# A change to a kernel

A Trainium2 kernel in Tile. Each change is traced through the code before it is run; then its result is given, and at the end why.

## The kernel

This version passes the check below.

~~~python
import math
from contextlib import ExitStack
import concourse.bass as bass
import concourse.tile as tile
from concourse import mybir
from concourse.masks import make_identity
from concourse._compat import with_exitstack
F32 = mybir.dt.float32
AF = mybir.ActivationFunctionType
ALU = mybir.AluOpType
AX = mybir.AxisListType
PSUM = bass.MemoryType.PSUM
P = 128
EPS = 1e-5
@with_exitstack
def tile_perceiver_layer(
    ctx: ExitStack,
    tc: tile.TileContext,
    x: bass.AP,
    context: bass.AP,
    wqT: bass.AP,
    bq: bass.AP,
    wk: bass.AP,
    bk: bass.AP,
    wvT: bass.AP,
    bv: bass.AP,
    woT: bass.AP,
    bo: bass.AP,
    wlT: bass.AP,
    wrT: bass.AP,
    att_l: bass.AP,
    att_r: bass.AP,
    wfT: bass.AP,
    ln_gamma: bass.AP,
    ln_beta: bass.AP,
    router_wT: bass.AP,
    router_b: bass.AP,
    w1: bass.AP,
    b1: bass.AP,
    w2: bass.AP,
    b2: bass.AP,
    out: bass.AP,
):
    nc = tc.nc
    B, T, D = x.shape
    S = context.shape[1]
    NT = B * T
    NTT = NT // P
    ND = D // P
    H = 8
    HD = D // H
    E = b2.shape[0]
    NP1 = w1.shape[1]
    NP2 = w2.shape[1]
    SB = 512
    NSB = -(-S // SB)
    SCALE = 1.0 / math.sqrt(D / 16)
    xf = x.flatten_outer_dims()
    outf = out.flatten_outer_dims()
    const = ctx.enter_context(tc.tile_pool(name="const", bufs=1))
    stream = ctx.enter_context(tc.tile_pool(name="stream", bufs=2))
    small = ctx.enter_context(tc.tile_pool(name="small", bufs=4))
    work = ctx.enter_context(tc.tile_pool(name="work", bufs=2))
    ident = const.tile([P, P], F32, name="ident")
    make_identity(nc, ident)
    eps = const.tile([P, 1], F32, name="eps")
    nc.vector.memset(eps, EPS)
    xs = const.tile([P, NTT, D], F32, name="xs")
    nc.sync.dma_start(out=xs, in_=xf.rearrange("(t p) d -> p t d", p=P))
    def load_cols(src, name):
        t = const.tile([P, src.shape[1]], F32, name=name)
        nc.scalar.dma_start(out=t, in_=src)
        return t
    def load_rows(src, name):
        t = const.tile([P, src.shape[0]], F32, name=name)
        nc.scalar.dma_start(out=t, in_=src.partition_broadcast(P))
        return t
    bq_sb = load_cols(bq, "bq_sb")
    bk_sb = load_cols(bk, "bk_sb")
    bv_sb = load_cols(bv, "bv_sb")
    b1_sb = load_cols(b1, "b1_sb")
    bo_sb = load_rows(bo, "bo_sb")
    gamma_sb = load_rows(ln_gamma, "gamma_sb")
    beta_sb = load_rows(ln_beta, "beta_sb")
    attl_sb = load_rows(att_l, "attl_sb")
    attr_sb = load_rows(att_r, "attr_sb")
    rb_sb = load_rows(router_b, "rb_sb")
    b2_sb = const.tile([E, D], F32, name="b2_sb")
    nc.scalar.dma_start(out=b2_sb, in_=b2)
    rw_sb = const.tile([P, ND, E], F32, name="rw_sb")
    nc.scalar.dma_start(out=rw_sb, in_=router_wT)
    same = const.tile([P, P], F32, name="same")
    nc.gpsimd.memset(same, 0.0)
    for i in range(P // T):
        nc.gpsimd.memset(same[i * T : (i + 1) * T, i * T : (i + 1) * T], 1.0)
    stacked = const.tile([P, T], F32, name="stacked")
    nc.vector.tensor_tensor(stacked, ident[:, 0:T], ident[:, T : 2 * T], ALU.add)
    before = const.tile([P, E, E], F32, name="before")
    nc.gpsimd.memset(before, 0.0)
    for e in range(1, E):
        nc.gpsimd.memset(before[:, e, 0:e], 1.0)
    hT = const.tile([P, ND, NT], F32, name="hT")
    gates = const.tile([P, NTT, E], F32, name="gates")
    def layernorm(dst, src):
        stats = small.tile([P, 6], F32, tag="stats", name="stats")
        mv = small.tile([P, 2], F32, tag="mv", name="mv")
        rstd = small.tile([P, 1], F32, tag="rstd", name="rstd")
        nc.vector.bn_stats(out=stats, in_=src)
        nc.vector.bn_aggr(out=mv, in_=stats)
        nc.scalar.activation(rstd, mv[:, 1:2], AF.Sqrt, bias=eps)
        nc.vector.reciprocal(rstd, rstd)
        nc.vector.tensor_scalar(dst, src, mv[:, 0:1], rstd, ALU.subtract, ALU.mult)
    with ExitStack() as attn:
        wpool = attn.enter_context(tc.tile_pool(name="wpool", bufs=3))
        ps = attn.enter_context(tc.tile_pool(name="ps", bufs=2, space=PSUM))
        def load_weight(src, eng):
            t = wpool.tile([P, ND, D], F32, tag="w", name="w")
            eng.dma_start(out=t, in_=src.rearrange("(k p) e -> p k e", p=P))
            return t
        def transpose_tile(dst, src, t):
            tr = ps.tile([P, ND, P], F32, tag="tr", name="tr")
            for k in range(ND):
                nc.tensor.transpose(tr[:, k, :], src[:, k * P : (k + 1) * P], ident)
            nc.vector.tensor_copy(dst[:, :, t * P : (t + 1) * P], tr)
        def project_T(dst, w, src, bias):
            for m in range(ND):
                mm = ps.tile([P, NT], F32, tag="mm", name="mm", bufs=3)
                for k in range(ND):
                    nc.tensor.matmul(
                        mm,
                        w[:, k, m * P : (m + 1) * P],
                        src[:, k, :],
                        start=(k == 0),
                        stop=(k == ND - 1),
                    )
                if bias is None:
                    nc.vector.tensor_copy(dst[:, m, :], mm)
                else:
                    nc.scalar.activation(
                        dst[:, m, :], mm, AF.Identity, bias=bias[:, m : m + 1]
                    )
        def project(w, src, t):
            mm = ps.tile([P, D], F32, tag="mm", name="mm", bufs=3)
            for k in range(ND):
                nc.tensor.matmul(
                    mm,
                    src[:, k, t * P : (t + 1) * P],
                    w[:, k, :],
                    start=(k == 0),
                    stop=(k == ND - 1),
                )
            return mm
        with ExitStack() as cross:
            cpool = cross.enter_context(tc.tile_pool(name="cpool", bufs=8))
            tpool = cross.enter_context(tc.tile_pool(name="tpool", bufs=2))
            one = cross.enter_context(tc.tile_pool(name="one", bufs=1))
            wq_sb = load_weight(wqT, nc.sync)
            wk_sb = load_weight(wk, nc.sync)
            wv_sb = load_weight(wvT, nc.gpsimd)
            wo_sb = load_weight(woT, nc.gpsimd)
            for t in range(NTT):
                xn = work.tile([P, D], F32, tag="xn", name="xn")
                layernorm(xn, xs[:, t, :])
                transpose_tile(hT, xn, t)
            qT = one.tile([P, ND, NT], F32, tag="qT", name="qT")
            project_T(qT, wq_sb, hT, bq_sb)
            qkT = one.tile([P, ND, NT], F32, tag="qkT", name="qkT")
            project_T(qkT, wk_sb, qT, None)
            qb = one.tile([P, NTT], F32, tag="qb", name="qb")
            qb_ps = ps.tile([P, NTT], F32, tag="sc", name="qb_ps")
            for t in range(NTT):
                for k in range(ND):
                    nc.tensor.matmul(
                        qb_ps[:, t : t + 1],
                        qT[:, k, t * P : (t + 1) * P],
                        bk_sb[:, k : k + 1],
                        start=(k == 0),
                        stop=(k == ND - 1),
                    )
            nc.vector.tensor_scalar(qb, qb_ps, SCALE, None, ALU.mult)
            for t in range(NTT):
                cs = {}
                for j in range(NSB):
                    n = min(SB, S - j * SB)
                    for i in range(2):
                        src = context[2 * t + i, j * SB : j * SB + n, :]
                        if n == SB:
                            c = cpool.tile([P, SB // P, D], F32, tag="c", name="c")
                            nc.sync.dma_start(
                                out=c, in_=src.rearrange("(c p) d -> p c d", p=P)
                            )
                        else:
                            assert n <= P
                            c = cpool.tile([P, 1, D], F32, tag="cl", name="cl", bufs=3)
                            nc.sync.dma_start(out=c[:n, 0, :], in_=src)
                        cs[j, i] = c
                sc = one.tile([P, S], F32, tag="sc", name="sc")
                mx = small.tile([P, NSB], F32, tag="mx", name="mx")
                for j in range(NSB):
                    n = min(SB, S - j * SB)
                    cT = []
                    for i in range(2):
                        ct = tpool.tile([P, ND, SB], F32, tag="cT", name="cT")
                        for k in range(ND):
                            tr = ps.tile([P, SB], F32, tag="tr", name="tr")
                            for c in range(-(-n // P)):
                                w = min(P, n - c * P)
                                nc.tensor.transpose(
                                    tr[:, c * P : c * P + w],
                                    cs[j, i][:w, c, k * P : (k + 1) * P],
                                    ident[:w, :w],
                                )
                            if k % 2:
                                nc.scalar.copy(ct[:, k, :n], tr[:, :n])
                            else:
                                nc.vector.tensor_copy(ct[:, k, :n], tr[:, :n])
                        cT.append(ct)
                    sc_ps = ps.tile([P, SB], F32, tag="sc", name="sc_ps")
                    for k in range(ND):
                        for i in range(2):
                            r = t * P + i * T
                            nc.tensor.matmul(
                                sc_ps[i * T : (i + 1) * T, :n],
                                qkT[:, k, r : r + T],
                                cT[i][:, k, :n],
                                start=(k == 0),
                                stop=(k == ND - 1),
                            )
                    blk = sc[:, j * SB : j * SB + n]
                    nc.scalar.activation(
                        blk, sc_ps[:, :n], AF.Identity, bias=qb[:, t : t + 1], scale=SCALE
                    )
                    nc.vector.tensor_reduce(mx[:, j : j + 1], blk, AX.X, ALU.max)
                nmax = small.tile([P, 1], F32, tag="nmax", name="nmax")
                nc.vector.tensor_reduce(nmax, mx, AX.X, ALU.max, negate=True)
                ssum = small.tile([P, 1], F32, tag="ssum", name="ssum")
                nc.scalar.activation(sc, sc, AF.Exp, bias=nmax, accum_out=ssum)
                rsum = small.tile([P, 1], F32, tag="rsum", name="rsum")
                nc.vector.reciprocal(rsum, ssum)
                av = ps.tile([P, D], F32, tag="mm", name="av", bufs=3)
                for j in range(NSB):
                    n = min(SB, S - j * SB)
                    nch = -(-n // P)
                    tr = ps.tile([P, SB // P, P], F32, tag="tr", name="tr")
                    for c in range(nch):
                        w = min(P, n - c * P)
                        s0 = j * SB + c * P
                        nc.tensor.transpose(tr[:w, c, :], sc[:, s0 : s0 + w], ident)
                    pT = tpool.tile([P, SB // P, P], F32, tag="pT", name="pT")
                    w = min(P, n)
                    nc.vector.tensor_copy(pT[:w, :nch, :], tr[:w, :nch, :])
                    for c in range(nch):
                        for i in range(2):
                            nc.tensor.matmul(
                                av[i * T : (i + 1) * T, :],
                                pT[:w, c, i * T : (i + 1) * T],
                                cs[j, i][:w, c, :],
                                start=(j == 0 and c == 0),
                                stop=(j == NSB - 1 and c == nch - 1),
                            )
                avg = work.tile([P, D], F32, tag="xn", name="avg")
                nc.vector.tensor_scalar(avg, av, rsum, None, ALU.mult)
                transpose_tile(hT, avg, t)
            vT = one.tile([P, ND, NT], F32, tag="qT", name="vT")
            project_T(vT, wv_sb, hT, bv_sb)
            for t in range(NTT):
                mm = project(wo_sb, vT, t)
                nc.gpsimd.tensor_tensor(xs[:, t, :], xs[:, t, :], bo_sb, ALU.add)
                nc.vector.tensor_tensor(xs[:, t, :], mm, xs[:, t, :], ALU.add)
        with ExitStack() as selfa:
            one = selfa.enter_context(tc.tile_pool(name="selfone", bufs=1))
            wide = selfa.enter_context(tc.tile_pool(name="wide", bufs=2))
            probs = [one.tile([P, H, P], F32, tag=f"probs{i}", name=f"probs{i}") for i in range(2)]
            for pr in probs:
                nc.gpsimd.memset(pr, 0.0)
            wl_sb = load_weight(wlT, nc.gpsimd)
            wr_sb = load_weight(wrT, nc.gpsimd)
            wf_sb = load_weight(wfT, nc.gpsimd)
            hs = one.tile([P, NTT, D], F32, tag="hs", name="hs")
            for t in range(NTT):
                layernorm(hs[:, t, :], xs[:, t, :])
                transpose_tile(hT, hs[:, t, :], t)
            def half_score(dst, f, att):
                lk = wide.tile([P, H, HD], F32, tag="lk", name="lk")
                nc.vector.scalar_tensor_tensor(lk, f, 0.01, f, ALU.mult, ALU.max)
                nc.vector.tensor_tensor(
                    lk, lk, att.unsqueeze(1).to_broadcast([P, H, HD]), ALU.mult
                )
                nc.vector.tensor_reduce(dst, lk, AX.X, ALU.add)
            def per_head(a):
                return a.unsqueeze(2).to_broadcast([a.shape[0], H, T])
            for t in range(NTT):
                fl = wide.tile([P, H, HD], F32, tag="fl", name="fl")
                fr = wide.tile([P, H, HD], F32, tag="fr", name="fr")
                nc.scalar.copy(fl.rearrange("p h d -> p (h d)"), project(wl_sb, hT, t))
                nc.scalar.copy(fr.rearrange("p h d -> p (h d)"), project(wr_sb, hT, t))
                sl = small.tile([P, H], F32, tag="sl", name="sl")
                sr = small.tile([P, H], F32, tag="sr", name="sr")
                half_score(sl, fl, attl_sb)
                half_score(sr, fr, attr_sb)
                dg = wide.tile([P, H, T], F32, tag="dg", name="dg")
                nc.vector.tensor_tensor(
                    dg,
                    stacked.unsqueeze(1).to_broadcast([P, H, T]),
                    per_head(sr),
                    ALU.mult,
                )
                srb = ps.tile([P, H, T], F32, tag="sc", name="srb")
                nc.tensor.matmul(srb, same, dg, start=True, stop=True)
                score = wide.tile([P, H, T], F32, tag="score", name="score")
                nc.vector.tensor_tensor(score, srb, per_head(sl), ALU.add)
                mx = small.tile([P, H], F32, tag="mxh", name="mxh")
                nc.vector.tensor_reduce(mx, score, AX.X, ALU.max)
                nc.vector.tensor_tensor(score, score, per_head(mx), ALU.subtract)
                nc.scalar.activation(score, score, AF.Exp)
                ssum = small.tile([P, H], F32, tag="sumh", name="sumh")
                nc.vector.tensor_reduce(ssum, score, AX.X, ALU.add)
                nc.vector.reciprocal(ssum, ssum)
                pr = probs[t % 2]
                for i in range(P // T):
                    r = slice(i * T, (i + 1) * T)
                    nc.vector.tensor_tensor(
                        pr[r, :, i * T : (i + 1) * T],
                        score[r],
                        per_head(ssum[r, :]),
                        ALU.mult,
                    )
                prT = wide.tile([P, H, P], F32, tag="prT", name="prT")
                for g in range(2):
                    tr = ps.tile([P, H // 2, P], F32, tag="tr", name="tr")
                    for c in range(H // 2):
                        nc.tensor.transpose(tr[:, c, :], pr[:, g * (H // 2) + c, :], ident)
                    nc.scalar.copy(prT[:, g * (H // 2) : (g + 1) * (H // 2), :], tr)
                sa_ps = ps.tile([P, ND, P], F32, tag="mm", name="sa_ps", bufs=3)
                for h in range(H):
                    r = (h % 2) * HD
                    nc.tensor.matmul(
                        sa_ps[r : r + HD, h // 2, :],
                        fr[:, h, :],
                        prT[:, h, :],
                        start=True,
                        stop=True,
                    )
                saT = wide.tile([P, ND, P], F32, tag="saT", name="saT")
                nc.scalar.copy(saT, sa_ps)
                y = wide.tile([P, D], F32, tag="y", name="y")
                nc.vector.tensor_tensor(y, project(wf_sb, saT, 0), hs[:, t, :], ALU.add)
                layernorm(y, y)
                nc.gpsimd.tensor_tensor(y, y, gamma_sb, ALU.mult)
                nc.gpsimd.tensor_tensor(y, y, beta_sb, ALU.add)
                nc.vector.tensor_tensor(xs[:, t, :], xs[:, t, :], y, ALU.add)
            for t in range(NTT):
                xn = work.tile([P, D], F32, tag="xn", name="xn")
                layernorm(xn, xs[:, t, :])
                transpose_tile(hT, xn, t)
            lg_ps = ps.tile([P, NTT, E], F32, tag="sc", name="lg_ps")
            for t in range(NTT):
                for k in range(ND):
                    nc.tensor.matmul(
                        lg_ps[:, t, :],
                        hT[:, k, t * P : (t + 1) * P],
                        rw_sb[:, k, :],
                        start=(k == 0),
                        stop=(k == ND - 1),
                    )
            lg = one.tile([P, NTT, E], F32, tag="lg", name="lg")
            nc.vector.tensor_tensor(
                lg, lg_ps, rb_sb.unsqueeze(1).to_broadcast([P, NTT, E]), ALU.add
            )
            rank = one.tile([P, NTT, E], F32, tag="rank", name="rank")
            full = [P, NTT, E, E]
            above = one.tile(full, F32, tag="above", name="above")
            equal = one.tile(full, F32, tag="equal", name="equal")
            other = lg.unsqueeze(2).to_broadcast(full)
            mine = lg.unsqueeze(3).to_broadcast(full)
            nc.vector.tensor_tensor(above, other, mine, ALU.is_gt)
            nc.vector.tensor_tensor(equal, other, mine, ALU.is_equal)
            nc.vector.tensor_tensor(
                equal, equal, before.unsqueeze(1).to_broadcast(full), ALU.mult
            )
            nc.vector.tensor_tensor(above, above, equal, ALU.add)
            nc.vector.tensor_reduce(rank, above, AX.X, ALU.add)
            top = one.tile([P, NTT], F32, tag="top", name="top")
            nc.vector.tensor_reduce(top, lg, AX.X, ALU.max)
            nc.vector.tensor_tensor(
                lg, lg, top.unsqueeze(2).to_broadcast([P, NTT, E]), ALU.subtract
            )
            nc.scalar.activation(lg, lg, AF.Exp)
            nc.vector.scalar_tensor_tensor(lg, rank, 1.5, lg, ALU.is_lt, ALU.mult)
            nc.vector.tensor_reduce(top, lg, AX.X, ALU.add)
            nc.vector.reciprocal(top, top)
            nc.vector.tensor_tensor(
                gates, lg, top.unsqueeze(2).to_broadcast([P, NTT, E]), ALU.mult
            )
            tr = ps.tile([P, NT], F32, tag="tr", name="tr")
            for t in range(NTT):
                nc.tensor.transpose(tr[:E, t * P : (t + 1) * P], gates[:, t, :], ident)
            gatesT = one.tile([E, NT], F32, tag="gatesT", name="gatesT")
            nc.vector.tensor_copy(gatesT, tr[:E, :])
            for t in range(NTT):
                mm = ps.tile([P, D], F32, tag="mm", name="mm", bufs=3)
                nc.tensor.matmul(
                    mm, gatesT[:, t * P : (t + 1) * P], b2_sb, start=True, stop=True
                )
                nc.vector.tensor_tensor(xs[:, t, :], mm, xs[:, t, :], ALU.add)
    with ExitStack() as ffn:
        gpool = ffn.enter_context(tc.tile_pool(name="gpool", bufs=12))
        hps = ffn.enter_context(tc.tile_pool(name="hps", bufs=2, space=PSUM))
        ops = ffn.enter_context(tc.tile_pool(name="ops", bufs=1, space=PSUM))
        PC = w1.shape[4] // (2 * ND * P)
        NC1 = NP1 * PC
        NC2 = NC1 // NP2
        for e in range(E):
            gs = []
            for i in range(NP1):
                w1_sb = stream.tile([P, ND, 2, PC * P], F32, tag="w1", name="w1_sb")
                nc.sync.dma_start(out=w1_sb.rearrange("p a b c -> p (a b c)"), in_=w1[e, i, :, 0, :])
                g = gpool.tile([P, PC, NT], F32, tag="g", name="g")
                for c in range(PC):
                    hp = []
                    for half in range(2):
                        h = hps.tile([P, NT], F32, tag=f"h{half}", name=f"h{half}")
                        for k in range(ND):
                            nc.tensor.matmul(
                                h,
                                w1_sb[:, k, half, c * P : (c + 1) * P],
                                hT[:, k, :],
                                start=(k == 0),
                                stop=(k == ND - 1),
                            )
                        hp.append(h)
                    col = e * 2 * NC1 + i * PC + c
                    nc.scalar.activation(
                        g[:, c, :], hp[0], AF.Silu, bias=b1_sb[:, col : col + 1]
                    )
                    nc.vector.scalar_tensor_tensor(
                        g[:, c, :],
                        hp[1],
                        b1_sb[:, col + NC1 : col + NC1 + 1],
                        g[:, c, :],
                        ALU.add,
                        ALU.mult,
                    )
                gs.append(g)
            os = [ops.tile([P, D], F32, tag=f"o{t}", name=f"o{t}") for t in range(NTT)]
            for i in range(NP2):
                w2_sb = stream.tile([P, NC2, D], F32, tag="w2", name="w2_sb")
                nc.sync.dma_start(out=w2_sb, in_=w2[e, i])
                for c in range(NC2):
                    n = i * NC2 + c
                    for t in range(NTT):
                        nc.tensor.matmul(
                            os[t],
                            gs[n // PC][:, n % PC, t * P : (t + 1) * P],
                            w2_sb[:, c, :],
                            start=(n == 0),
                            stop=(n == NC1 - 1),
                        )
            for t in range(NTT):
                nc.vector.scalar_tensor_tensor(
                    xs[:, t, :],
                    os[t],
                    gates[:, t, e : e + 1],
                    xs[:, t, :],
                    ALU.mult,
                    ALU.add,
                )
                if e == E - 1:
                    nc.sync.dma_start(out=outf[t * P : (t + 1) * P, :], in_=xs[:, t, :])
def _layout(v):
    import numpy as np
    a = {k: np.asarray(x) for k, x in v.items()}
    def cols(b):
        return b.reshape(-1, P).T
    w1, w2 = a["L0_ffn_w1"], a["L0_ffn_w2"]
    E, H2, D = w1.shape
    hid = H2 // 2
    w1p = w1.reshape(E, 2, hid // 256, 256, D // P, P).transpose(0, 2, 5, 4, 1, 3)
    w1p = w1p.reshape(E, hid // 256, P, 1, -1)
    w2p = w2.reshape(E, D, hid // 512, 4, P).transpose(0, 2, 4, 3, 1)
    rw = a["L0_ffn_router_w"].T.reshape(D // P, P, E).transpose(1, 0, 2)
    laid = {
        "x": a["x"],
        "context": a["ctx_1024"],
        "wqT": a["L0_xattn_Wq"].T,
        "bq": cols(a["L0_xattn_bq"]),
        "wk": a["L0_xattn_Wk"],
        "bk": cols(a["L0_xattn_bk"]),
        "wvT": a["L0_xattn_Wv"].T,
        "bv": cols(a["L0_xattn_bv"]),
        "woT": a["L0_xattn_Wo"].T,
        "bo": a["L0_xattn_bo"],
        "wlT": a["L0_attn_Wl"].T,
        "wrT": a["L0_attn_Wr"].T,
        "att_l": a["L0_attn_att_l"].reshape(-1),
        "att_r": a["L0_attn_att_r"].reshape(-1),
        "wfT": a["L0_attn_Wf"].T,
        "ln_gamma": a["L0_attn_ln_gamma"],
        "ln_beta": a["L0_attn_ln_beta"],
        "router_wT": rw,
        "router_b": a["L0_ffn_router_b"],
        "w1": w1p,
        "b1": cols(a["L0_ffn_b1"]),
        "w2": w2p,
        "b2": a["L0_ffn_b2"],
    }
    return {k: np.ascontiguousarray(x) for k, x in laid.items()}
def kernel(**inputs):
    import concourse.bacc as _bacc
    import concourse.tile as _tile
    from concourse import mybir as _mybir
    from concourse.bass_utils import run_bass_kernel_spmd as _run
    nc = _bacc.Bacc("TRN2", target_bir_lowering=False, num_devices=1)
    arrays, args = {}, []
    for name, a in _layout(inputs).items():
        arrays[f"in_{name}_dram"] = a
        args.append(
            nc.dram_tensor(
                f"in_{name}_dram", a.shape, _mybir.dt.from_np(a.dtype), kind="ExternalInput"
            ).ap()
        )
    shape = inputs["x"].shape
    args.append(nc.dram_tensor("out_0_dram", shape, F32, kind="ExternalOutput").ap())
    with _tile.TileContext(nc) as tc:
        tile_perceiver_layer(tc, *args)
    r = _run(nc, [arrays], core_ids=[0])
    return r.results[0]["out_0_dram"]
~~~

## The check

Each version is built for the chip and then run in the instruction-level simulator with its race detector on. The run must end, and the outputs must be finite and agree with the reference within bounds. A version can fail by a data race, a semaphore race, a deadlock, NaN or inf, wrong values, a read of memory that it has not written, or a refusal by the build. The simulator fills memory that was never written with NaN and refuses most reads of bytes that still belong to an earlier tile. Tile gives a tile its slot at its first write; tiles of one tag take their slots in the order in which the code first writes them, while other ready work may be reordered; a deadlock over slots is found when the kernel is built.

## Change 1, to the kernel above

~~~diff
--- before.py
+++ after.py
@@ -58,7 +58,6 @@
     xf = x.flatten_outer_dims()
     outf = out.flatten_outer_dims()
     const = ctx.enter_context(tc.tile_pool(name="const", bufs=1))
-    stream = ctx.enter_context(tc.tile_pool(name="stream", bufs=2))
     small = ctx.enter_context(tc.tile_pool(name="small", bufs=4))
     work = ctx.enter_context(tc.tile_pool(name="work", bufs=2))
     ident = const.tile([P, P], F32, name="ident")
@@ -71,17 +70,14 @@
         t = const.tile([P, src.shape[1]], F32, name=name)
         nc.scalar.dma_start(out=t, in_=src)
         return t
-    def load_rows(src, name):
-        t = const.tile([P, src.shape[0]], F32, name=name)
+    def load_rows(src, name, pool=const):
+        t = pool.tile([P, src.shape[0]], F32, name=name)
         nc.scalar.dma_start(out=t, in_=src.partition_broadcast(P))
         return t
     bq_sb = load_cols(bq, "bq_sb")
     bk_sb = load_cols(bk, "bk_sb")
     bv_sb = load_cols(bv, "bv_sb")
     b1_sb = load_cols(b1, "b1_sb")
-    bo_sb = load_rows(bo, "bo_sb")
-    gamma_sb = load_rows(ln_gamma, "gamma_sb")
-    beta_sb = load_rows(ln_beta, "beta_sb")
     attl_sb = load_rows(att_l, "attl_sb")
     attr_sb = load_rows(att_r, "attr_sb")
     rb_sb = load_rows(router_b, "rb_sb")
@@ -99,8 +95,37 @@
     nc.gpsimd.memset(before, 0.0)
     for e in range(1, E):
         nc.gpsimd.memset(before[:, e, 0:e], 1.0)
-    hT = const.tile([P, ND, NT], F32, name="hT")
-    gates = const.tile([P, NTT, E], F32, name="gates")
+    tri = const.tile([P, P], F32, name="tri")
+    nc.gpsimd.memset(tri, 1.0)
+    nc.gpsimd.affine_select(
+        out=tri, in_=tri, pattern=[[1, P]], compare_op=ALU.is_gt, fill=0.0, base=0,
+        channel_multiplier=-1,
+    )
+    ones = const.tile([P, P], F32, name="ones")
+    nc.gpsimd.memset(ones, 1.0)
+    first = const.tile([P, E], F32, name="first")
+    for e in range(E):
+        nc.gpsimd.memset(first[:, e : e + 1], float(e * NT))
+    masks = const.tile([P, NTT, E], F32, name="masks")
+    place = const.tile([P, NTT, 2], mybir.dt.int32, name="place")
+    weight = const.tile([P, NTT, 2], F32, name="weight")
+    counts = const.tile([1, E], mybir.dt.int32, name="counts")
+    dram = ctx.enter_context(tc.tile_pool(name="dram", bufs=1, space=bass.MemoryType.DRAM))
+    sorted_x = dram.tile([E * NT, D], F32, name="sorted_x")
+    sorted_y = dram.tile([E * NT, D], F32, name="sorted_y")
+    NPAN = NP1 + NP2
+    PAN = w1.shape[4]
+    EARLY, LATE = 3, 13
+    early = ctx.enter_context(tc.tile_pool(name="early", bufs=EARLY))
+    panels = {}
+    def load_panel(n, pool):
+        e, i = divmod(n, NPAN)
+        t = pool.tile([P, PAN], F32, tag="panel", name="panel")
+        src = w1[e, i, :, 0, :] if i < NP1 else w2[e, i - NP1].rearrange("p c d -> p (c d)")
+        nc.sync.dma_start(out=t, in_=src)
+        panels[n] = t
+    for n in range(EARLY):
+        load_panel(n, early)
     def layernorm(dst, src):
         stats = small.tile([P, 6], F32, tag="stats", name="stats")
         mv = small.tile([P, 2], F32, tag="mv", name="mv")
@@ -111,6 +136,12 @@
         nc.vector.reciprocal(rstd, rstd)
         nc.vector.tensor_scalar(dst, src, mv[:, 0:1], rstd, ALU.subtract, ALU.mult)
     with ExitStack() as attn:
+        wide_const = attn.enter_context(tc.tile_pool(name="wide_const", bufs=1))
+        hT = wide_const.tile([P, ND, NT], F32, name="hT")
+        xr = wide_const.tile([P, NTT, D], F32, name="xr")
+        bo_sb = load_rows(bo, "bo_sb", wide_const)
+        gamma_sb = load_rows(ln_gamma, "gamma_sb", wide_const)
+        beta_sb = load_rows(ln_beta, "beta_sb", wide_const)
         wpool = attn.enter_context(tc.tile_pool(name="wpool", bufs=3))
         ps = attn.enter_context(tc.tile_pool(name="ps", bufs=2, space=PSUM))
         def load_weight(src, eng):
@@ -151,7 +182,7 @@
                 )
             return mm
         with ExitStack() as cross:
-            cpool = cross.enter_context(tc.tile_pool(name="cpool", bufs=8))
+            cpool = cross.enter_context(tc.tile_pool(name="cpool", bufs=7))
             tpool = cross.enter_context(tc.tile_pool(name="tpool", bufs=2))
             one = cross.enter_context(tc.tile_pool(name="one", bufs=1))
             wq_sb = load_weight(wqT, nc.sync)
@@ -277,6 +308,7 @@
             wr_sb = load_weight(wrT, nc.gpsimd)
             wf_sb = load_weight(wfT, nc.gpsimd)
             hs = one.tile([P, NTT, D], F32, tag="hs", name="hs")
+            scattered = []
             for t in range(NTT):
                 layernorm(hs[:, t, :], xs[:, t, :])
                 transpose_tile(hT, hs[:, t, :], t)
@@ -349,124 +381,178 @@
                 nc.gpsimd.tensor_tensor(y, y, gamma_sb, ALU.mult)
                 nc.gpsimd.tensor_tensor(y, y, beta_sb, ALU.add)
                 nc.vector.tensor_tensor(xs[:, t, :], xs[:, t, :], y, ALU.add)
-            for t in range(NTT):
-                xn = work.tile([P, D], F32, tag="xn", name="xn")
+                xn = xr[:, t, :]
                 layernorm(xn, xs[:, t, :])
-                transpose_tile(hT, xn, t)
-            lg_ps = ps.tile([P, NTT, E], F32, tag="sc", name="lg_ps")
-            for t in range(NTT):
+                tr = ps.tile([P, ND, P], F32, tag="tr", name="tr")
+                for k in range(ND):
+                    nc.tensor.transpose(tr[:, k, :], xn[:, k * P : (k + 1) * P], ident)
+                rT = wide.tile([P, ND, P], F32, tag="rT", name="rT")
+                nc.vector.tensor_copy(rT, tr)
+                lg_ps = ps.tile([P, E], F32, tag="sc", name="lg_ps")
                 for k in range(ND):
                     nc.tensor.matmul(
-                        lg_ps[:, t, :],
-                        hT[:, k, t * P : (t + 1) * P],
-                        rw_sb[:, k, :],
-                        start=(k == 0),
-                        stop=(k == ND - 1),
-                    )
-            lg = one.tile([P, NTT, E], F32, tag="lg", name="lg")
-            nc.vector.tensor_tensor(
-                lg, lg_ps, rb_sb.unsqueeze(1).to_broadcast([P, NTT, E]), ALU.add
-            )
-            rank = one.tile([P, NTT, E], F32, tag="rank", name="rank")
-            full = [P, NTT, E, E]
-            above = one.tile(full, F32, tag="above", name="above")
-            equal = one.tile(full, F32, tag="equal", name="equal")
-            other = lg.unsqueeze(2).to_broadcast(full)
-            mine = lg.unsqueeze(3).to_broadcast(full)
-            nc.vector.tensor_tensor(above, other, mine, ALU.is_gt)
-            nc.vector.tensor_tensor(equal, other, mine, ALU.is_equal)
-            nc.vector.tensor_tensor(
-                equal, equal, before.unsqueeze(1).to_broadcast(full), ALU.mult
-            )
-            nc.vector.tensor_tensor(above, above, equal, ALU.add)
-            nc.vector.tensor_reduce(rank, above, AX.X, ALU.add)
-            top = one.tile([P, NTT], F32, tag="top", name="top")
-            nc.vector.tensor_reduce(top, lg, AX.X, ALU.max)
-            nc.vector.tensor_tensor(
-                lg, lg, top.unsqueeze(2).to_broadcast([P, NTT, E]), ALU.subtract
-            )
-            nc.scalar.activation(lg, lg, AF.Exp)
-            nc.vector.scalar_tensor_tensor(lg, rank, 1.5, lg, ALU.is_lt, ALU.mult)
-            nc.vector.tensor_reduce(top, lg, AX.X, ALU.add)
-            nc.vector.reciprocal(top, top)
-            nc.vector.tensor_tensor(
-                gates, lg, top.unsqueeze(2).to_broadcast([P, NTT, E]), ALU.mult
-            )
-            tr = ps.tile([P, NT], F32, tag="tr", name="tr")
+                        lg_ps, rT[:, k, :], rw_sb[:, k, :], start=(k == 0), stop=(k == ND - 1)
+                    )
+                lg = small.tile([P, E], F32, tag="lg", name="lg")
+                nc.vector.tensor_tensor(lg, lg_ps, rb_sb, ALU.add)
+                full = [P, E, E]
+                above = small.tile(full, F32, tag="above", name="above")
+                equal = small.tile(full, F32, tag="equal", name="equal")
+                other = lg.unsqueeze(1).to_broadcast(full)
+                mine = lg.unsqueeze(2).to_broadcast(full)
+                nc.vector.tensor_tensor(above, other, mine, ALU.is_gt)
+                nc.vector.tensor_tensor(equal, other, mine, ALU.is_equal)
+                nc.vector.tensor_tensor(equal, equal, before, ALU.mult)
+                nc.vector.tensor_tensor(above, above, equal, ALU.add)
+                rank = small.tile([P, E], F32, tag="rank", name="rank")
+                nc.vector.tensor_reduce(rank, above, AX.X, ALU.add)
+                nc.vector.tensor_scalar(masks[:, t, :], rank, 1.5, None, ALU.is_lt)
+                pos = ps.tile([P, E], F32, tag="sc", name="pos")
+                for u in range(t + 1):
+                    nc.tensor.matmul(
+                        pos, tri if u == t else ones, masks[:, u, :], start=(u == 0), stop=(u == t)
+                    )
+                picks = small.tile([P, 2, E], F32, tag="picks", name="picks")
+                nc.vector.tensor_scalar(picks[:, 0, :], rank, 0.5, None, ALU.is_lt)
+                nc.vector.tensor_scalar(picks[:, 1, :], rank, 1.0, None, ALU.is_equal)
+                top = small.tile([P, 1], F32, tag="top", name="top")
+                nc.vector.tensor_reduce(top, lg, AX.X, ALU.max, negate=True)
+                told = small.tile([P, 2, E], F32, tag="told", name="told")
+                nc.scalar.activation(told[:, 1, :], lg, AF.Exp, bias=top)
+                nc.vector.tensor_tensor(told[:, 1, :], told[:, 1, :], masks[:, t, :], ALU.mult)
+                norm = small.tile([P, 1], F32, tag="norm", name="norm")
+                nc.vector.tensor_reduce(norm, told[:, 1, :], AX.X, ALU.add)
+                nc.vector.reciprocal(norm, norm)
+                nc.vector.tensor_scalar(told[:, 1, :], told[:, 1, :], norm, None, ALU.mult)
+                nc.vector.tensor_tensor(told[:, 0, :], pos, first, ALU.add)
+                both = small.tile([P, 2, 2, E], F32, tag="both", name="both")
+                nc.vector.tensor_tensor(
+                    both,
+                    picks.unsqueeze(2).to_broadcast([P, 2, 2, E]),
+                    told.unsqueeze(1).to_broadcast([P, 2, 2, E]),
+                    ALU.mult,
+                )
+                found = small.tile([P, 2, 2], F32, tag="found", name="found")
+                nc.vector.tensor_reduce(found, both, AX.X, ALU.add)
+                nc.vector.tensor_copy(place[:, t, :], found[:, :, 0])
+                nc.vector.tensor_copy(weight[:, t, :], found[:, :, 1])
+                for c in range(2):
+                    scattered.append(
+                        nc.gpsimd.indirect_dma_start(
+                            out=sorted_x,
+                            out_offset=bass.IndirectOffsetOnAxis(ap=place[:, t, c : c + 1], axis=0),
+                            in_=xn,
+                            in_offset=None,
+                        )
+                    )
+                tg = ps.tile([E, P], F32, tag="tr", name="tg")
+                nc.tensor.transpose(tg, told[:, 1, :], ident)
+                gT = small.tile([E, P], F32, tag="gT", name="gT")
+                nc.scalar.copy(gT, tg)
+                mm = ps.tile([P, D], F32, tag="mm", name="mm", bufs=3)
+                nc.tensor.matmul(mm, gT, b2_sb, start=True, stop=True)
+                nc.vector.tensor_tensor(xs[:, t, :], mm, xs[:, t, :], ALU.add)
+            cnt = ps.tile([1, E], F32, tag="sc", name="cnt")
             for t in range(NTT):
-                nc.tensor.transpose(tr[:E, t * P : (t + 1) * P], gates[:, t, :], ident)
-            gatesT = one.tile([E, NT], F32, tag="gatesT", name="gatesT")
-            nc.vector.tensor_copy(gatesT, tr[:E, :])
-            for t in range(NTT):
-                mm = ps.tile([P, D], F32, tag="mm", name="mm", bufs=3)
                 nc.tensor.matmul(
-                    mm, gatesT[:, t * P : (t + 1) * P], b2_sb, start=True, stop=True
-                )
-                nc.vector.tensor_tensor(xs[:, t, :], mm, xs[:, t, :], ALU.add)
+                    cnt, ones[:, 0:1], masks[:, t, :], start=(t == 0), stop=(t == NTT - 1)
+                )
+            nc.vector.tensor_copy(counts, cnt)
     with ExitStack() as ffn:
-        gpool = ffn.enter_context(tc.tile_pool(name="gpool", bufs=12))
-        hps = ffn.enter_context(tc.tile_pool(name="hps", bufs=2, space=PSUM))
-        ops = ffn.enter_context(tc.tile_pool(name="ops", bufs=1, space=PSUM))
-        PC = w1.shape[4] // (2 * ND * P)
+        late = ffn.enter_context(tc.tile_pool(name="late", bufs=LATE))
+        rows = ffn.enter_context(tc.tile_pool(name="rows", bufs=2))
+        cols = ffn.enter_context(tc.tile_pool(name="cols", bufs=2))
+        gpool = ffn.enter_context(tc.tile_pool(name="gpool", bufs=2))
+        tps = ffn.enter_context(tc.tile_pool(name="tps", bufs=2, space=PSUM))
+        hps = ffn.enter_context(tc.tile_pool(name="hps", bufs=3, space=PSUM))
+        ops = ffn.enter_context(tc.tile_pool(name="ops", bufs=2, space=PSUM))
+        PC = PAN // (2 * ND * P)
         NC1 = NP1 * PC
         NC2 = NC1 // NP2
+        NB = NT // P
+        engines = [mybir.EngineType.PE, mybir.EngineType.Activation, mybir.EngineType.DVE, mybir.EngineType.SP]
+        def load_rows_of(e):
+            r = rows.tile([P, NB, D], F32, tag="r", name="r")
+            nc.scalar.dma_start(
+                out=r, in_=sorted_x[e * NT : (e + 1) * NT, :].rearrange("(j p) d -> p j d", p=P)
+            )
+            return r
+        def turn(r, j):
+            tr = tps.tile([P, ND, P], F32, tag="t", name="t")
+            for k in range(ND):
+                nc.tensor.transpose(tr[:, k, :], r[:, j, k * P : (k + 1) * P], ident)
+            xT = cols.tile([P, ND, P], F32, tag="xT" if j else "x0", name="xT", bufs=3 if j else 2)
+            nc.vector.tensor_copy(xT, tr)
+            return xT
+        def block(e, j, xT, r):
+            g = gpool.tile([P, NC1, P], F32, tag="g", name="g")
+            for n in range(NC1):
+                w = panels[e * NPAN + n // PC].rearrange(
+                    "p (k h c) -> p k h c", k=ND, h=2
+                )
+                h = hps.tile([P, 2, P], F32, tag="h", name="h")
+                for half in range(2):
+                    for k in range(ND):
+                        nc.tensor.matmul(
+                            h[:, half, :],
+                            w[:, k, half, (n % PC) * P : (n % PC + 1) * P],
+                            xT[:, k, :],
+                            start=(k == 0),
+                            stop=(k == ND - 1),
+                        )
+                col = e * 2 * NC1 + n
+                nc.scalar.activation(
+                    g[:, n, :], h[:, 0, :], AF.Silu, bias=b1_sb[:, col : col + 1]
+                )
+                nc.vector.scalar_tensor_tensor(
+                    g[:, n, :],
+                    h[:, 1, :],
+                    b1_sb[:, col + NC1 : col + NC1 + 1],
+                    g[:, n, :],
+                    ALU.add,
+                    ALU.mult,
+                )
+            ahead = turn(r, j + 1) if j + 1 < NB else None
+            o = ops.tile([P, D], F32, tag="o", name="o")
+            for n in range(NC1):
+                w = panels[e * NPAN + NP1 + n // NC2].rearrange("p (c d) -> p c d", c=NC2)
+                nc.tensor.matmul(
+                    o, g[:, n, :], w[:, n % NC2, :], start=(n == 0), stop=(n == NC1 - 1)
+                )
+            y = work.tile([P, D], F32, tag="y", name="y")
+            nc.scalar.copy(y, o)
+            nc.scalar.dma_start(out=sorted_y[e * NT + j * P : e * NT + (j + 1) * P, :], in_=y)
+            if j + 1 < NB:
+                with tc.If(held[e] > (j + 1) * P):
+                    block(e, j + 1, ahead, r)
+        held = [
+            nc.values_load(counts[0:1, e : e + 1], engines=engines, min_val=0, max_val=NT)
+            for e in range(E)
+        ]
+        asked = EARLY
+        r = load_rows_of(0)
+        xT = turn(r, 0)
         for e in range(E):
-            gs = []
-            for i in range(NP1):
-                w1_sb = stream.tile([P, ND, 2, PC * P], F32, tag="w1", name="w1_sb")
-                nc.sync.dma_start(out=w1_sb.rearrange("p a b c -> p (a b c)"), in_=w1[e, i, :, 0, :])
-                g = gpool.tile([P, PC, NT], F32, tag="g", name="g")
-                for c in range(PC):
-                    hp = []
-                    for half in range(2):
-                        h = hps.tile([P, NT], F32, tag=f"h{half}", name=f"h{half}")
-                        for k in range(ND):
-                            nc.tensor.matmul(
-                                h,
-                                w1_sb[:, k, half, c * P : (c + 1) * P],
-                                hT[:, k, :],
-                                start=(k == 0),
-                                stop=(k == ND - 1),
-                            )
-                        hp.append(h)
-                    col = e * 2 * NC1 + i * PC + c
-                    nc.scalar.activation(
-                        g[:, c, :], hp[0], AF.Silu, bias=b1_sb[:, col : col + 1]
-                    )
-                    nc.vector.scalar_tensor_tensor(
-                        g[:, c, :],
-                        hp[1],
-                        b1_sb[:, col + NC1 : col + NC1 + 1],
-                        g[:, c, :],
-                        ALU.add,
-                        ALU.mult,
-                    )
-                gs.append(g)
-            os = [ops.tile([P, D], F32, tag=f"o{t}", name=f"o{t}") for t in range(NTT)]
-            for i in range(NP2):
-                w2_sb = stream.tile([P, NC2, D], F32, tag="w2", name="w2_sb")
-                nc.sync.dma_start(out=w2_sb, in_=w2[e, i])
-                for c in range(NC2):
-                    n = i * NC2 + c
-                    for t in range(NTT):
-                        nc.tensor.matmul(
-                            os[t],
-                            gs[n // PC][:, n % PC, t * P : (t + 1) * P],
-                            w2_sb[:, c, :],
-                            start=(n == 0),
-                            stop=(n == NC1 - 1),
-                        )
-            for t in range(NTT):
+            while asked < min(E * NPAN, e * NPAN + EARLY + LATE):
+                load_panel(asked, early if asked % (EARLY + LATE) < EARLY else late)
+                asked += 1
+            r_next = load_rows_of(e + 1) if e + 1 < E else None
+            xT_next = turn(r_next, 0) if e + 1 < E else None
+            block(e, 0, xT, r)
+            r, xT = r_next, xT_next
+        for t in range(NTT):
+            for c in range(2):
+                y = rows.tile([P, D], F32, tag="back", name="back", bufs=4)
+                nc.gpsimd.indirect_dma_start(
+                    out=y,
+                    out_offset=None,
+                    in_=sorted_y,
+                    in_offset=bass.IndirectOffsetOnAxis(ap=place[:, t, c : c + 1], axis=0),
+                )
                 nc.vector.scalar_tensor_tensor(
-                    xs[:, t, :],
-                    os[t],
-                    gates[:, t, e : e + 1],
-                    xs[:, t, :],
-                    ALU.mult,
-                    ALU.add,
-                )
-                if e == E - 1:
-                    nc.sync.dma_start(out=outf[t * P : (t + 1) * P, :], in_=xs[:, t, :])
+                    xs[:, t, :], y, weight[:, t, c : c + 1], xs[:, t, :], ALU.mult, ALU.add
+                )
+            nc.sync.dma_start(out=outf[t * P : (t + 1) * P, :], in_=xs[:, t, :])
 def _layout(v):
     import numpy as np
     a = {k: np.asarray(x) for k, x in v.items()}
~~~

### Trace

1. Hunks in diff order.
 - Pools: `stream` goes. `load_rows` gains a pool argument. `bo_sb`, `gamma_sb`, `beta_sb` and `hT` move to `wide_const`.
 - New constants: `tri`, `ones`, `first`, `masks`, `place`, `weight`, `counts`.
 - DRAM tiles `sorted_x` and `sorted_y`, each `[E * NT, D]`.
 - `early` holds 3 panel slots, and `late` will hold 13.
 - `cpool` goes from 8 to 7 buffers.
 - The router becomes one pass per token tile, with ranks, positions, two indirect scatters and the b2 term.
 - The FFN becomes sorted blocks of 128 rows, with `tc.If` around the later blocks, then indirect gathers.
 - PSUM in the FFN: `tps` 2, `hps` 3, `ops` 2, which is 7 of 8 banks.

2. Shapes. `context[2 * t + i]` with `stacked` built from `ident[:, 0:T]` and `ident[:, T : 2 * T]` gives T=64. `(h % 2) * HD` with ND slots for `h // 2` gives HD=64, D=512, ND=4. `_layout` makes a w1 panel 4·2·256 = 2048 floats and a w2 panel 4·512 = 2048 floats, 8192 bytes each. So `PAN` serves both and PC=2. B, E and the hidden size are not printed. NT=512, E=8 and hidden 2048 (NP1=8, NP2=4, NPAN=12) are taken as an example.

3. Does the FFN space fit with those numbers?
 - Constants, rounded to 32 bytes: 14880.
 - `small`: 1792·4 = 7168.
 - `work`, tags `xn` and `y`: 8192.
 - `early`: 24576. `late`: 106496.
 - `rows`: 16384 + 8192 = 24576.
 - `cols`: 2·2048 + 3·2048 = 10240. `gpool`: 2·8192 = 16384.
 - Sum: 212512, against about 208 KiB. It fits by a few hundred bytes with the example sizes.
 
 The cross phase starts from 54816 (constants, `small`, `work`, `early`). It adds 22528 for `wide_const`, 24576 for `wpool`, 57344 + 6144 for `cpool`, 20480 for `tpool` and 16416 for `qT`, `qkT`, `qb`. That makes 202304, leaving about 10,500 bytes for `sc`, which is enough for S up to about 2,600.

4. Can 7 `c` buffers deadlock? One t keeps 2·(full 512 blocks) tiles alive until the `av` matmuls. Six at most are needed when S < 2048. Only S ≥ 2048 would need 8. S is not printed, so this stays a small doubt.

5. Panel ring. At e=0 `asked` runs 3..15, so panels 0..15 are held and block 0 needs 0..11. At e=1 panels 16..27 load: 16, 17, 18 go to `early`, replacing 0, 1, 2, and 19..27 go to `late`, replacing 3..11. All of those were read by expert 0. In general n < e·NPAN+16 gives n−16 < e·NPAN, so no live panel is needed back. The ring closes, provided NPAN ≤ 16.

6. Is the position right? `affine_select` evaluates −p+m > 0, so tri[p,m]=1 for p<m. `matmul(pos, tri, masks)` gives for token m the number of earlier tokens in its tile that picked e, and `ones` adds the whole tiles u<t. Token 0 of t=0 gets 0. At t=3 three `ones` matmuls precede the `tri` one. Adding `first` = e·512 gives a unique row, at most 4095, exact in fp32 and in the int32 copy. `picks` has one 1 per rank and `found[:, c, :]` extracts row and gate. Indices within one scatter are distinct, since each (expert, position) is held by one token. That satisfies the uniqueness demanded by the Trainium skill's page "DMA: Bandwidth & Descriptors".

7. Gates: exp(lg−max) times the mask, divided by its sum, equals the old top-2 gate. `told[:, 1, :]` is transposed to `[E, P]` and multiplies `b2_sb`. The b2 addition to `xs` follows the layernorm that filled `xr`, so the FFN input is unaffected. Values close.

8. PSUM in `block`: `h` holds two halves of 128 columns in one bank. Half 0 runs k=0..3 to its end, then half 1 starts. The Trainium skill's page "PSUM — Partial Sum Buffer" says a `first_mm` clears the bank's bits but keeps data. Half 0 never accumulates again, so its sum survives.

9. Nested blocks: `ahead = turn(r, j + 1)` is made before the `If`, for j+1 = 1, 2, 3. Tag `xT` has 3 slots and `x0` has 2 for `xT` and `xT_next`. No slot is wanted while its holder waits. `values_load` covers PE, Activation, DVE and SP, and the body issues on PE, Activation and DVE, with its store on the Activation queue. This closes.

10. Who writes `sorted_x`? The only writes are the eight scatters (4 tiles, c=0 and 1), each of 128 rows: 1024 row writes in all. `sorted_x` has 8·512 = 4096 rows. There is no memset or zero-filling DMA of it in the printed code. Rows e·512+held[e] up to e·512+511 are therefore never written.

11. Who reads it? `load_rows_of(0)` reads `sorted_x[0 : 512, :]` unconditionally, and the same call serves each later e. Is the read limited by `held`? No: `tc.If(held[e] > (j + 1) * P)` guards only the blocks, not the load. Only 1024 of 4096 rows exist, so at least 3072 unwritten rows are read. Since two picks are distinct and there are 512 tokens, an expert is full only if every token picks it. At most two experts can be so.

12. Is the unwritten data consumed? `turn(r, 0)` transposes all 128 rows of block 0, and `turn(r, 1)` runs outside the `If` even when `held[e]` ≤ 128. If the load is let through, those transposes read fill NaN. A count that is not a multiple of 128 also sends tail rows through Silu and both matmuls. If the transpose forms the product with `ident`, NaN·0 reaches the valid tokens too. If it only moves data, NaN stays in its own token columns, ends in unused `sorted_y` rows, and the final values could be right. The Trainium skill does not say which holds for a NaN.

13. Does the gather repair or repeat this? It uses `place`, whose rows were in a block that ran: row position q < held[e], so block q//128 is either 0 or guarded by a true condition. Gathered rows of `sorted_y` were written. Only the `sorted_x` load is at fault.

14. Order between scatters and loads: `scattered` collects instructions and nothing uses it. Both sides name the tile `sorted_x`, so the order rests on the dependency tracking of the DRAM tile. The printed lines show no bypass of it.

15. Weighing. The certain fact on every schedule is that `load_rows_of` reads DRAM rows that nothing wrote, before any FFN arithmetic. NaN on the way through the transposes would follow from the same cause, if the load were let through. Tight space and S are lesser doubts. A pass remains possible if the check tolerates NaN confined to unused rows. The forecast is a read of never-written memory at the first `load_rows_of`.

Verdict before the run: it reads memory that it has not written, or goes out of bounds (chance of passing: 38 in 100).

### Result

The version produced NaN or inf.

~~~text
NonfiniteError: sorted_x_126 has 204800 nan elements, 78.125%
~~~

## Trying a fix

Steps 10 and 11 found it. `sorted_x_126` is `sorted_x`. With the example sizes, 204800 NaN elements at 78.125% make 400 of the 512 rows that `load_rows_of(0)` reads; 112 were scattered. A repair must write every row beforehand; `sorted_y` likewise has unwritten rows.

~~~diff
--- before.py
+++ after.py
@@ -140,4 +140,11 @@
         hT = wide_const.tile([P, ND, NT], F32, name="hT")
         xr = wide_const.tile([P, NTT, D], F32, name="xr")
+        nc.gpsimd.memset(xr, 0.0)
+        for buf in (sorted_x, sorted_y):
+            for e in range(E):
+                nc.scalar.dma_start(
+                    out=buf[e * NT : (e + 1) * NT, :].rearrange("(j p) d -> p j d", p=P),
+                    in_=xr,
+                )
         bo_sb = load_rows(bo, "bo_sb", wide_const)
         gamma_sb = load_rows(ln_gamma, "gamma_sb", wide_const)
~~~

Every row of both DRAM tiles holds zero before a scatter or block store replaces some, so padded rows stay finite through the FFN. `xr` is idle until the router, so no SBUF is added. The new risk is ordering: zero fills must land before scatters and stores, and `layernorm` into `xr` must wait for them; Tile's tracking should give both. A later fault in the conditional blocks or the nearly full space may still show. Chance of passing: 68 in 100.

The patched version passed the check.

The pass confirms that defined padding removes the NaN; the patched version was not run on a chip. It cures the fault; the writes of `layernorm` to `xr` must now wait for the 2·E fills that read it, sixteen if E = 8. The `sorted_y` fill was not tested alone. Two wordings go too far: `load_rows_of(0)` is only likely, as no expert is named, and "must write every row" holds for `sorted_x` under this whole-slice load; for `sorted_y`, whose gathered rows are all written by step 13, no run shows the need.

## Why change 1 failed

The rule comes from the check's text: memory never written holds NaN, so a load has to stay within rows that some write reached. Before the change the FFN read `hT`, which `transpose_tile` had filled for every token, and no row was padding.

On a chip the padding is stale DRAM. Tokens stay in separate columns in the FFN matmuls, and only `turn` could mix rows through `ident`, so harm is unclear.

The trace in hindsight. The cause was reached; the outcome named, a read of unwritten memory or out of bounds, differs from the reported NaN, which is the same unwritten rows seen by the finite check. Steps 10 and 11 decided it. Step 13's "Only the `sorted_x` load is at fault" is untested, because the patched version also fills `sorted_y`.

The run got past the build, so the space and slot doubts of steps 3 and 4 are settled for these inputs. The figures fit the NT and D of step 2's example; E = 8 and the hidden size of 2048 stay assumptions. The order between scatters and loads in step 14 held in the passing run. The handling of NaN by the transpose in step 12 stays open.

To carry over. When dense work is replaced by scattering rows into a fixed-capacity scratch table, compare the rows written with the rows each unconditional load reads; a runtime `If` on later blocks does not shrink a load issued before it.
